# A change to a kernel

A Trainium2 kernel in raw Bass. Each change is traced through the code before it is run; then its result is given, and at the end why.

## The inputs

From the reference program:

~~~python
kernel_name = 'mk_audio_tower_d2_tok_audfeat512_r4_f5960c'
~~~

The reference program's inputs, by name, type and shape:

~~~text
x: float32 [16, 375, 128]
L0_tok_Wl: float32 [124, 128]
L0_tok_bl: float32 [124]
L0_tok_bias: float32 [128]
L0_tok_Wc: float32 [512, 128, 31]
L0_tok_bc: float32 [512]
L0_tok_W2: float32 [128, 512]
L0_tok_b2: float32 [128]
L0_attn_gamma: float32 [128]
L0_attn_beta: float32 [128]
L0_attn_w_qkv: float32 [1536, 128]
L0_attn_b_qkv: float32 [1536]
L0_attn_w_pos: float32 [512, 128]
L0_attn_w_out: float32 [128, 512]
L0_attn_b_out: float32 [128]
L0_attn_u_bias: float32 [8, 64]
L0_attn_v_bias: float32 [8, 64]
L0_ffn_gate_w: float32 [8, 128]
L0_ffn_w1: float32 [8, 256, 128]
L0_ffn_w2: float32 [8, 128, 256]
L0_ffn_sg_gate: float32 [256, 128]
L0_ffn_sg_up: float32 [256, 128]
L0_ffn_sg_down: float32 [128, 256]
L1_attn_w_in: float32 [384, 128]
L1_attn_b_in: float32 [384]
L1_attn_w_out: float32 [128, 128]
L1_attn_b_out: float32 [128]
L1_ffn_gate_w: float32 [64, 128]
L1_ffn_gate_b: float32 [64]
L1_ffn_w1: float32 [64, 128, 64]
L1_ffn_w3: float32 [64, 128, 64]
L1_ffn_w2: float32 [64, 64, 128]
~~~

## The kernel

This version passes the check below. Parts that the changes do not touch are left out, as marked.

~~~python
from contextlib import ExitStack
import numpy as np
import concourse.bass as bass
from concourse import mybir
F32 = mybir.dt.float32
F16 = mybir.dt.float16
BF16 = mybir.dt.bfloat16
U32 = mybir.dt.uint32
ALU = mybir.AluOpType
ACT = mybir.ActivationFunctionType
AX = mybir.AxisListType
B, T, C = 16, 375, 128
TAPS = 31
TOK = T - TAPS + 1
J = 3
A = TOK // J
# ... lines 17 to 20 left out
TW = TT + TAPS - 1
TP = TILES * TT
BROW = TW * HEADS_T
HID = 512
OC = HID // 128
H0, DH = 8, 64
E0, F0 = 8, 256
E1, F1, CAP = 64, 64, 256
# ... lines 29 to 34 stand in the diff
ALPHA = 1.6732632423543772848170429916717
LAMBDA = 1.0507009873554804934193349852946
EPS = 1e-5
UNITS = H0 * J
NE = 8
FILLS = 8
NHID = 2 * (E0 + 1)
PAIRS = H0 // 2
# ... lines 43 to 50 left out
PRODUCTS = [(0, (0, 1, 2, 3)), (2, (0, 2)), (1, (0, 1)), (4, (2, 3)), (3, (1, 3)),
            (5, (0,)), (6, (2,)), (7, (1,)), (8, (3,))]
GROUPS = [(0, 1), (2, 3), (4,), (5, 6), (7, 8)]
NPROD = len(PRODUCTS)
# ... lines 55 to 80 left out
def unit(u):
# ... lines 82 to 160 left out
    for r, use in enumerate(PROJ):
# ... lines 162 to 182 left out
    for use, t in uses:
# ... lines 184 to 189 left out
    for use, _ in uses:
# ... lines 191 to 193 left out
BANKS = 5
# ... lines 195 to 198 left out
C_USES = [("group", o, n) for o in range(OC) for n in range(len(GROUPS))] + [("w2", r) for r in range(2)]
# ... lines 200 to 221 left out
def pair_of(x):
    return x // 2 if isinstance(x, int) else Index(x.reg, x.off // 2, 1)
def parity(x):
    return (x if isinstance(x, int) else x.off) % 2
# ... lines 226 to 228 left out
        at = lambda n: back(b, -n) if have(n) else None
        self.b, self.parity = b, parity(b)
# ... lines 231 to 234 left out
        self.before = "first" if isinstance(b, int) and b == 1 else "full"
# ... lines 236 to 238 left out
def build(nc, dram, out, per):
    ctx = ExitStack()
    totals, named = {}, {}
    def sb(name, shape, dt=F32):
        return ctx.enter_context(nc.sbuf_tensor(name, shape, dt))
    class Signal:
        def __init__(self, name, each=1, by=1, primed=0):
            self.h, self.name, self.by, self.primed = ctx.enter_context(nc.semaphore(name)), name, by, primed
            self.each = each if each else per.get(name, 1)
            named[name] = self
        def at(self, b, k):
            return times(b, self.each * self.by) + (k + self.primed) * self.by
    with ctx:
        ident = sb("ident", [128, 128])
# ... lines 253 to 289 left out
        tokens = sb("tokens", [A, J])
# ... lines 291 to 375 left out
        gsum = sb("gsum", [A, J])
# ... lines 377 to 383 left out
        rows = [sb(f"rows{i}", [A, J, ROW]) for i in range(2)]
        sc = sb("sc", [A, J, E1])
# ... lines 386 to 391 left out
        mr = sb("mr", [A, J, E1])
        sel = sb("sel", [A, J, E1], BF16)
        carry = sb("carry", [A, E1])
        pos = sb("pos", [A, J, E1])
        slot_i = [sb(f"slot_i{i}", [A, J * 8], U32) for i in range(2)]
        W = [ctx.enter_context(nc.psum_tensor(f"W{i}", [128, 512], F32)) for i in range(BANKS)]
        L = ctx.enter_context(nc.psum_tensor("L", [128, 512], F32))
        Cb = [ctx.enter_context(nc.psum_tensor(f"Cb{i}", [128, 512], F32)) for i in range(2)]
        s_first = ctx.enter_context(nc.semaphore("logit_weights_loaded"))
        s_tokw = ctx.enter_context(nc.semaphore("tok_weights_loaded"))
        s_curw = ctx.enter_context(nc.semaphore("layer_weights_loaded"))
        s_stage = [ctx.enter_context(nc.semaphore(f"conv_stage_loaded{i}")) for i in range(3)]
        s_pad = ctx.enter_context(nc.semaphore("pads_zeroed"))
        s_zero = ctx.enter_context(nc.semaphore("band_zeroed"))
        s_held = ctx.enter_context(nc.semaphore("pool_held"))
        s_bandz = ctx.enter_context(nc.semaphore("band_dram_zeroed"))
        s_sum = ctx.enter_context(nc.semaphore("filter_sums_ready"))
        s_hi = ctx.enter_context(nc.semaphore("conv_hi_ready"))
        s_lo = ctx.enter_context(nc.semaphore("conv_lo_ready"))
        s_store = [ctx.enter_context(nc.semaphore(f"filters_stored{i}")) for i in range(SETUP_RING)]
        s_ident = ctx.enter_context(nc.semaphore("half_identity_ready"))
        s_set = ctx.enter_context(nc.semaphore("setup_dve_step"))
        s_pos = ctx.enter_context(nc.semaphore("setup_pos_ready"))
        s_posu = ctx.enter_context(nc.semaphore("setup_pos_used"))
        s_bias = ctx.enter_context(nc.semaphore("score_biases_ready"))
        s_off = ctx.enter_context(nc.semaphore("score_offsets_ready"))
        s_setup = ctx.enter_context(nc.semaphore("setup_done"))
        s_split = ctx.enter_context(nc.semaphore("split_weights_loaded"))
        s_whi = ctx.enter_context(nc.semaphore("layer_hi_ready"))
        s_vb = ctx.enter_context(nc.semaphore("value_bias_projected"))
        s_fill = ctx.enter_context(nc.semaphore("slots_emptied"))
# ... lines 423 to 438 left out
        xh_ready = [Signal("xh_ready"), Signal("late_xh_ready", 2), Signal("mix_xh_ready")]
# ... lines 440 to 462 left out
        y_added = Signal("y_added", E0 + 1)
# ... lines 464 to 472 left out
        step_main = Signal("dve_step_main", None)
        step_mix = Signal("dve_step_mix", None)
        step_late = Signal("dve_step_late", None)
        step_tok = Signal("dve_step_tok", None)
        rows_sent = [Signal(f"rows_sent{i}", J * 8, 16, primed=1 - i) for i in range(2)]
# ... lines 478 to 489 left out
        step_conv = Signal("dve_step_conv", None)
        step_seq = Signal("dve_step_phases", None)
# ... lines 492 to 502 left out
        def wait_freed(eng, ro, use):
# ... lines 504 to 516 left out
            sig = named[name]
            eng.wait_ge(sig.h, sig.at(back(ro.b, ago + behind), k))
# ... lines 519 to 531 left out
        filters_d = nc.dram_tensor("filters_dram", (CHUNKS, C, 2 * KT * 128), F16, kind="Internal").ap()
        band_skew = [bass.AP(tensor=band_d.tensor, offset=r * TILES * TT * BROW,
                             ap=[[BROW + HEADS_T, TT], [TT * BROW, TILES], [1, LK]]) for r in range(2)]
        band_rows = [band_d[r].rearrange("i t n -> t i n") for r in range(2)]
        first_loads = [(wlT, dram["wlT"]), (tok_bl, dram["tok_bl"].partition_broadcast(TT)),
                       (tok_mask, dram["tok_mask"])]
        tok_loads = [(ident, dram["ident"]), (tok_bias, dram["tok_bias"]), (conv_b, dram["conv_b"]),
                     (w2T, dram["w2T"]), (b2, dram["b2"].partition_broadcast(A))]
        layer_loads = [(beta, dram["beta"]),
                       (q_b, dram["q_b"]), (k_b, dram["k_b"]), (v_b, dram["v_b"]), (peT, dram["peT"]), (wposT, dram["wposT"]), (woT, dram["woT"]), (bo, dram["bo"].partition_broadcast(A)),
                       (gate0T, dram["gate0T"]), (w2eT, dram["w2eT"]),
                       (sdT, dram["sdT"]), (winT, dram["winT"]),
                       (bin_row, dram["bin_row"].partition_broadcast(A)),
                       (bo1, dram["bo1"].partition_broadcast(A)),
                       (gate1_b, dram["gate1_b"].partition_broadcast(A)), (tri_f, dram["tri"])]
        prime_loads = [(slot_base, dram["slot_base"]), (uv, dram["uv"]), (tokens, dram["tokens"]),
                       (gamma, dram["gamma"]), (kvmask, dram["kvmask"]), (wo1T, dram["wo1T"]),
                       (gate1T, dram["gate1T"]), (bin_col, dram["bin_col"])]
        def ap(x):
            return x if isinstance(x, bass.AP) else x.ap()
        areas = [area_k[:, :], qv[:, :], area_h[:, :]]
        used = [0] * 3
        def carve(area, n):
            used[area] += n
            assert used[area] <= areas[area].shape[1]
            return areas[area][:, used[area] - n:used[area]]
        e_rows = [carve(0, 2 * ROW).rearrange("p (c n) -> p c n", c=2) for _ in range(NE)]
        e_w13 = [carve(0, 2 * F1) for _ in range(NE)]
        e_w2 = [carve(0, C)[0:F1, :] for _ in range(NE)]
        e_y = [carve(1, 2 * C).rearrange("p (c n) -> p c n", c=2) for _ in range(NE)]
        e_idx = [carve(1, 2).bitcast(U32) for _ in range(NE)]
        e_xT = [carve(1, CAP) for _ in range(2)]
# ... lines 564 to 570 stand in the diff
        t_th = Signal("t_tanh", NE)
        t_s = Signal("t_step", None)
        t_h = Signal("t_h_ready", NE)
        t_yps = Signal("t_y_full", NE)
        t_y = Signal("t_y_ready", NE)
        t_out = [Signal(f"t_added{i}", 2, 16, primed=1) for i in range(NE)]
        t_sum = ctx.enter_context(nc.semaphore("sums_joined"))
        sum_rows = -(-(NTOK + CAP) // CAP) * CAP
        odd_d = nc.dram_tensor("odd_sum_dram", (sum_rows, C), F32, kind="Internal").ap()
        sums = [out, odd_d]
        up_bank = W[3:] + Cb
# ... lines 582 to 585 left out
        def filter_of(i, half):
            o, (_, phase) = i // NPROD, PRODUCTS[i % NPROD]
            if len(phase) == 4:
                return f_p
            if phase in ((0, 2), (1, 3)):
                return f_ab[:, :, phase[0] * 128:(phase[0] + 1) * 128]
            if len(phase) == 2:
                return f_cd[:, :, phase[0] * 64:phase[0] * 64 + 128]
            return phases[STAGE_OF[o]][:, :, phase[0], :]
# ... lines 595 to 597 left out
        def wait_filter(eng, i):
            o, phase = i // NPROD, PRODUCTS[i % NPROD][1]
            if len(phase) == 1:
                wait_raw(eng, o)
            else:
                eng.wait_ge(s_sum, 3 * o + (3 if phase in ((0, 1), (2, 3)) else 2))
# ... lines 604 to 608 left out
        def _(sp):
            def load_turned(tb):
                if not (isinstance(tb, int) and tb == 0):
                    sp.wait_ge(lg_full.h, lg_full.at(back(tb, 1), 1))
                src = bass.AP(tensor=xTp.tensor, offset=times(tb, C * TP), ap=[[TP, C], [1, TP]])
                sp.dma_start(x_T[:, :], src).then_inc(xT_loaded.h, 16)
            def load_windows(tb):
                if not (isinstance(tb, int) and tb == 0):
                    sp.wait_ge(tok_full.h, tok_full.at(back(tb, 1), len(TOK_USE)))
                src = bass.AP(tensor=xpad.tensor, offset=times(tb, (TP + 30) * C),
                              ap=[[C, TW], [TT * C, TILES], [1, C]])
                sp.dma_start(x_win[:, :, :], src).then_inc(xw_loaded.h, 16)
            def write_bands(tb):
                sp.wait_ge(taps_ready.h, taps_ready.at(tb, 1))
                sp.dma_start(band_skew[parity(tb)], lg[:, :, :]).then_inc(band_out.h, 16)
            def read_band(tb, t):
                if t == 0:
                    sp.wait_ge(band_out.h, band_out.at(tb, 1))
                if t >= 2:
                    sp.wait_ge(tok_full.h, tok_full.at(tb, 1 + TOK_USE.index(f"bT{t - 2}")))
                sp.dma_start(band[:, t % 2, :], band_rows[parity(tb)][:, t, :]).then_inc(band_in[t % 2].h, 16)
            load_turned(0)
            for dst, src in first_loads:
                sp.dma_start(ap(dst) if not isinstance(dst, bass.AP) else dst, src).then_inc(s_first, 16)
            sp.wait_ge(s_zero, 1)
            for rows_d in band_rows:
                for t in range(0, TILES, 2):
                    sp.dma_start(rows_d[:, t:t + 2, :], band[:, :, :]).then_inc(s_bandz, 16)
            load_windows(0)
            load_turned(1)
            for dst, src in tok_loads:
                sp.dma_start(ap(dst) if not isinstance(dst, bass.AP) else dst, src).then_inc(s_tokw, 16)
            load_turned(2)
            sp.wait_ge(s_bandz, 64)
# ... lines 643 to 664 left out
            every_batch(sp, iteration)
            def load_rows(pr, i):
                sp.dma_start(e_rows[i], slots_e[pr * NE + i]).then_inc(t_load[i].h, 16)
            def load_weights(pr, i):
                e = pr * NE + i
                sp.dma_start(e_w13[i][:, 0:F1], dram["w1e"][e]).then_inc(t_load[i].h, 16)
                sp.dma_start(e_w13[i][:, F1:], dram["w3e"][e]).then_inc(t_load[i].h, 16)
                sp.dma_start(e_w2[i], dram["w2e"][e]).then_inc(t_load[i].h, 16)
            slots_e = slots_d.rearrange("(e c p) n -> e p c n", c=2, p=128)
# ... lines 674 to 681 stand in the diff
                for i in range(NE):
                    sp.wait_ge(t_y.h, t_y.at(pr - 1, i + 1))
                    load_rows(pr, i)
                    load_weights(pr, i)
        @block.gpsimd
        def _(pool):
            pool.memset(minus_half[:, :], -0.5)
# ... lines 689 to 691 left out
            def load_raw(o):
                pool.dma_start(stage[STAGE_OF[o]][:, 0:TAPS * 128], dram["wc"][o]).then_inc(s_stage[STAGE_OF[o]], 16)
            pool.wait_ge(s_bandz, 64)
            load_raw(0)
            for sig, (dst, src) in zip(t_out, prime_loads):
                pool.dma_start(ap(dst), src).then_inc(sig.h, 16)
            pool.dma_start(out[NTOK:, :], dram["empty_slots"][:, 0:C]).then_inc(h3_stored.h, 16)
# ... lines 699 to 706 left out
            for name in "wqT", "wkT", "wvT", "w1T", "sgT", "suT":
                n = dram[name].shape[1]
                pool.dma_start(w_stage[:, at:at + n], dram[name]).then_inc(s_split, 16)
                at += n
            def empty_slots(n):
                first = n * (E1 // FILLS)
                ins = pool.dma_start(slots_d.rearrange("(e s) n -> e (s n)", e=E1)[first:first + E1 // FILLS, :],
                                     dram["empty_slots"].rearrange("s n -> (s n)").unsqueeze(0)
# ... lines 715 to 717 left out
                else:
                    ins.then_inc(rows_sent[0].h, 16)
# ... lines 720 to 733 left out
            def add_expert(f, e):
                pool.wait_ge(y_scaled.h, y_scaled.at(f, e + 1))
                pool.tensor_tensor(h1[:, :], h1[:, :], xh[2][:, :, :].rearrange("p j c -> p (j c)"), ALU.add)\
                    .then_inc(y_added.h, 1)
            def scatter(b, first, n):
                pool.wait_ge(rows_ready.h, rows_ready.at(b, 1))
                hold()
                for m in range(first, first + n):
                    pool.indirect_dma_start(
                        out=slots_d, out_offset=bass.IndirectOffsetOnAxis(ap=slot_i[parity(b)][:, m:m + 1], axis=0),
                        in_=rows[parity(b)][:, m // 8, :], in_offset=None, bounds_check=SLOTS - 1, oob_is_err=False)\
                        .then_inc(rows_sent[parity(b)].h, 16)
            SENDS = J * 8
            def iteration(ro):
# ... lines 748 to 759 left out
                if ro.send is not None:
                    store_rows(ro.send)
                    if isinstance(ro.send, int) and ro.send == 0:
                        pool.wait_ge(s_fill, 16 * (FILLS - 1))
                        pool.wait_ge(rows_sent[0].h, 16)
                        pool.wait_ge(h3_stored.h, 16)
                for e in range(E0):
# ... lines 767 to 770 left out
                    if ro.send is not None:
                        scatter(ro.send, e * SENDS // E0, SENDS // E0)
# ... lines 773 to 778 left out
                if ro.next is not None:
                    power(ro.next, 1, 0)
            power(0, 1, 0)
            every_batch(pool, iteration)
            store_rows(B - 2)
            scatter(B - 2, 0, 4)
            power(B - 1, 1, 1)
            scatter(B - 2, 4, 10)
# ... lines 787 to 793 stand in the diff
                pool.wait_ge(t_y.h, t_y.at(pr, i + 1))
                if i >= 2:
                    pool.wait_ge(t_out[i - 2].h, t_out[i - 2].at(pr, 2))
                else:
                    pool.wait_ge(t_out[i + NE - 2].h, t_out[i + NE - 2].at(pr, 0))
                hold()
                for c in range(2):
                    pool.indirect_dma_start(
                        out=sums[i % 2], out_offset=bass.IndirectOffsetOnAxis(ap=e_idx[i][:, c:c + 1], axis=0),
                        in_=e_y[i][:, c, :], in_offset=None, bounds_check=NTOK + CAP - 1, oob_is_err=True,
                        compute_op=ALU.add).then_inc(t_out[i].h, 16)
            with pool.Fori(0, E1 // NE) as pr:
                for i in range(NE):
                    add_rows(pr, i)
            for i in range(NE):
                pool.wait_ge(t_out[i].h, t_out[i].at(E1 // NE - 1, 2))
            wide = 2048
            flat = lambda x: x[0:NTOK, :].rearrange("t c -> (t c)").rearrange("(r n) -> r n", n=wide)
# ... lines 812 to 814 left out
        def _(pe):
            def mm(o, l, r, start=True, stop=True):
                return pe.matmul(o, l, r, start=start, stop=stop)
# ... lines 818 to 849 left out
            def conv(k, begin, end):
                first_pair = isinstance(k, int) and k == 0
                for n in range(begin, end):
# ... lines 853 to 857 left out
                    if n == 0 or WORK[n - 1][1] != i:
                        if GROUPS[g][0] == i:
                            at = C_USES.index(("group", o, g))
                            if at >= 2:
                                _, was, which = C_USES[at - 2]
# ... lines 863 to 899 left out
            def late(b, unit, tb):
# ... lines 901 to 903 left out
                if use == "ln3":
# ... lines 905 to 908 left out
                    else:
                        pe.wait_ge(y_ready.h, y_ready.at(B - 1, TILES))
                    pe.wait_ge(xh_ready[1].h, xh_ready[1].at(b, 1))
# ... lines 912 to 937 left out
                elif use == "ln4":
                    pe.wait_ge(xh_ready[1].h, xh_ready[1].at(b, 2))
# ... lines 940 to 952 left out
            def step(ro, use, what):
                bank, full, _ = bank_of(ro, use)
# ... lines 955 to 1035 left out
            def iteration(ro):
                if ro.a is not None:
                    pe.wait_ge(xh_ready[0].h, xh_ready[0].at(ro.a, 1))
                    step(ro, ("ln", 1), lambda w: turn(w, xh[0]))
                conv_at(ro, 0)
                if ro.f is not None:
                    pe.wait_ge(o_ready.h, o_ready.at(ro.f, PAIRS))
                    if ro.before == "first":
                        for sig, n, m in zip(w_full, W_PER, W_AT["first"][1]):
                            if n > m:
                                pe.sem_inc(sig.h, n - m)
# ... lines 1047 to 1051 left out
                for r, use in enumerate(PROJ):
# ... lines 1053 to 1055 left out
                    if ro.f is not None and r == ro.order.ln2:
                        pe.wait_ge(xh_ready[2].h, xh_ready[2].at(ro.f, 1))
# ... lines 1058 to 1098 left out
            def positions():
                pe.wait_ge(s_curw, 16 * len(layer_loads))
                pe.wait_ge(lg_taken.h, lg_taken.at(4, 1))
                for g in range(H0 // 2):
                    mm(W[g][:, 0:TOK], wposT[:, g * 128:(g + 1) * 128], peT).then_inc(s_pos, 1)
                for c in range(4):
                    last = mm(W[4][0:A, 0:C], v_b[:, c:c + 1].to_broadcast((128, A)), woT[:, c, :],
                              start=(c == 0), stop=(c == 3))
                last.then_inc(s_vb, 1)
            def score_offsets(first):
                pe.wait_ge(s_posu, PAIRS)
                for h in range(first, first + PAIRS):
# ... lines 1111 to 1113 left out
                    mm(W[h % PAIRS][0:A, 0:TOK], vmu[half, g:g + 1].to_broadcast((DH, A)), posb[g][half, :]).then_inc(s_pos, 1)
            for c in range(CHUNKS):
# ... lines 1116 to 1122 left out
                conv(0, FIRST_OF[c], FIRST_OF[c + 1])
            score_offsets(0)
            for r in range(2):
                tok_out(0, r)
            score_offsets(PAIRS)
            pe.wait_ge(s_setup, 1)
            pe.wait_ge(s_off, H0)
            pe.wait_ge(s_ident, 1)
            every_batch(pe, iteration)
            for n in range(LATE_PARTS):
# ... lines 1133 to 1141 stand in the diff
                if i >= 4:
                    pe.wait_ge(t_h.h, t_h.at(pr, i - 3))
                mm(up_bank[i % 4][0:F1, 0:CAP], e_w13[i][:, 0:F1], e_xT[i % 2])
                mm(up_bank[i % 4][0:F1, CAP:], e_w13[i][:, F1:], e_xT[i % 2]).then_inc(t_hps.h, 1)
            def expert_down(pr, i):
                pe.wait_ge(t_h.h, t_h.at(pr, i + 1))
                if i >= 2:
                    pe.wait_ge(t_y.h, t_y.at(pr, i - 1))
                for c in range(2):
                    last = mm(y_bank[i % 2][:, c * C:(c + 1) * C], e_h[i % 4][:, c * 128:(c + 1) * 128], e_w2[i])
                last.then_inc(t_yps.h, 1)
            def experts(pr, lag):
                for i in range(0, NE + lag, 2):
                    for k in i, i + 1:
                        if k < NE:
# ... lines 1157 to 1160 left out
                    for k in i, i + 1:
                        if k < NE:
                            expert_up(pr, k)
            experts(0, 2)
            with pe.Fori(1, E1 // NE) as pr:
                experts(pr, 4)
        @block.scalar
        def _(act):
# ... lines 1169 to 1171 left out
            def tok_band(tb, n):
                act.wait_ge(tok_full.h, tok_full.at(tb, 1 + n))
                t = n // 2
                if n == 0 and not (isinstance(tb, int) and tb < 2):
                    act.wait_ge(y_split.h, y_split.at(back(pair_of(tb), 1), 1))
# ... lines 1177 to 1233 left out
            def late(b, unit):
# ... lines 1235 to 1237 left out
                act.activation(sc[:, :, :], L[0:A, 0:J * E1], ACT.Exp, scale=-1.0).then_inc(gate1_exp.h, 1)
# ... lines 1239 to 1243 left out
            def scaled(ro, e):
# ... lines 1245 to 1247 left out
                else:
                    act.wait_ge(y_added.h, y_added.at(ro.f, e))
# ... lines 1250 to 1318 left out
            def copy_positions(g):
# ... lines 1320 to 1322 left out
                act.activation(posb[g], W[g][:, 0:TOK], ACT.Identity, bias=k_b[:, g:g + 1], scale=WS).then_inc(s_posu, 1)
            def copy_offsets(first):
# ... lines 1325 to 1327 left out
                for h in range(first, first + PAIRS):
                    act.wait_ge(s_pos, PAIRS + h + 1)
                    act.activation(offset_of[:, h, :], W[h % PAIRS][0:A, 0:TOK], ACT.Copy).then_inc(s_off, 1)
            tok_exp(0)
            act.wait_ge(s_tokw, 16 * len(tok_loads))
            act.activation(ident_h[:, :], ident[0:A, 0:A], ACT.Copy).then_inc(s_ident, 1)
# ... lines 1334 to 1349 left out
            for dst, src in layer_loads:
                act.dma_start(ap(dst) if not isinstance(dst, bass.AP) else dst, src).then_inc(s_curw, 16)
# ... lines 1352 to 1375 left out
            for n in range(LATE_PARTS):
                late(B - 1, n)
            def expert_xT(pr, i):
                act.wait_ge(t_xps.h, t_xps.at(pr, i + 1))
                act.activation(e_xT[i % 2], W[i % 2][:, 0:CAP], ACT.Copy).then_inc(t_xT.h, 1)
            def expert_tanh(pr, i):
                act.wait_ge(t_hps.h, t_hps.at(pr, i + 1))
                act.activation(e_th[i % 4], up_bank[i % 4][0:F1, 0:CAP], ACT.Tanh, scale=0.5).then_inc(t_th.h, 1)
            def experts(pr):
                for i in range(0, NE, 2):
# ... lines 1386 to 1390 left out
            with act.Fori(1, E1 // NE) as pr:
                experts(pr)
        @block.vector
        def _(dve):
            class Chain:
                def __init__(self, sig):
                    self.sig, self.b, self.n = sig, 0, 0
                def start(self, b):
                    self.b, self.n = b, 0
                def link(self, ins):
                    self.n += 1
# ... lines 1402 to 1409 stand in the diff
            def tok_softmax(nb, part):
                if part == 0:
                    tok.start(nb)
                    dve.wait_ge(lg_full.h, lg_full.at(nb, 1))
                    if not (isinstance(nb, int) and nb == 0):
                        dve.wait_ge(band_out.h, band_out.at(nb, 0))
                    dve.tensor_tensor(lg[:, :, :], logits_bank(nb)[0:TT, 0:TILES * LK].rearrange("p (i n) -> p i n", i=TILES),
                                      tok_mask[:, :, :], ALU.add).then_inc(lg_taken.h, 1)
                    dve.wait_ge(lg_taken.h, lg_taken.at(nb, 1))
                    tok.link(dve.tensor_reduce(flat(lmax), by_head, AX.X, ALU.max))
                elif part == 1:
                    dve.tensor_tensor(by_head, by_head, over_taps(lmax), ALU.subtract).then_inc(lg_sub.h, 1)
                elif part == 2:
                    dve.wait_ge(lg_exp.h, lg_exp.at(nb, 1))
                    tok.link(dve.tensor_reduce(flat(lsum), by_head, AX.X, ALU.add))
                    tok.link(dve.reciprocal(lsum[:, :], lsum[:, :]))
                else:
                    dve.tensor_tensor(by_head, by_head, over_taps(lsum), ALU.mult).then_inc(taps_ready.h, 1)
            def phases_of_y(k, part):
                now, later = y_phases[:, :, :, 0:ML], y_phases[:, :, :, 1:ML + 1]
                two = lambda x: x.to_broadcast((C, 2, 2, ML))
                if part == 0:
                    phase.start(k)
                    first = 2 * k if isinstance(k, int) else Index(k.reg, 2 * k.off, 2)
                    for r in range(2):
                        dve.wait_ge(y_ready.h, y_ready.at(back(first, -r), TILES))
                    dve.tensor_tensor(seq_of[1][1], now[:, 1:3], two(now[:, 3:4]), ALU.subtract)
                    dve.tensor_tensor(seq_of[2][1], later[:, 0:2], two(now[:, 3:4]), ALU.subtract)
                elif part == 1:
                    phase.link(dve.tensor_tensor(dif, y_phases[:, 0:3:2, :, 0:ML + 1],
                                                 y_phases[:, 1:2, :, 0:ML + 1].to_broadcast((C, 2, 2, ML + 1)), ALU.subtract))
# ... lines 1441 to 1510 left out
            def norm_rows(b, n, src, g):
# ... lines 1512 to 1516 left out
                ins.then_inc(xh_ready[g].h, 1)
            def split_x(dst, x, link, ready):
                link(dve.tensor_copy(dst[:, 0, :], x[:, :]))
                dve.tensor_tensor(dst[:, 1, :], x[:, :], dst[:, 0, :], ALU.subtract).then_inc(ready.h, 1)
# ... lines 1521 to 1531 left out
            def late(b, unit):
# ... lines 1533 to 1543 left out
                elif unit == 1:
                    norm_var(1, link)
                elif unit == 2:
# ... lines 1547 to 1551 left out
                elif use == "q1":
                    dve.tensor_tensor(qT1, L[:, 0:TOK].rearrange("c (j a) -> c j a", j=J),
                                      bin_col[:, :].unsqueeze(2).to_broadcast((C, J, A)), ALU.add)\
# ... lines 1555 to 1559 left out
                elif use == "kv":
                    dve.tensor_tensor(kv, L[:, 0:C], kvmask[:, :], ALU.mult).then_inc(kv_ready.h, 1)
                elif use == "g":
                    dve.tensor_copy(G, L[:, 0:C]).then_inc(g_ready.h, 1)
                    h2v = h2[:, :].rearrange("p (j c) -> p j c", j=J)
                    link(dve.tensor_tensor(h2v, h2v, bo1[:, :].unsqueeze(1).to_broadcast((A, J, C)), ALU.add))
                elif use == "out1":
                    dve.wait_ge(h3_stored.h, h3_stored.at(b, 0))
                    dve.tensor_tensor(h3[:, :], L[0:A, 0:J * C], h2[:, :], ALU.add).then_inc(h3_ready.h, 1)
                elif unit == 10:
                    dve.wait_ge(h3_ready.h, h3_ready.at(b, 1))
                    norm_sums(h3[:, :], 1, link)
                    norm_var(1, link)
                elif unit == 12:
                    if not (isinstance(b, int) and b < 2):
                        dve.wait_ge(rows_sent[parity(b)].h, rows_sent[parity(b)].at(pair_of(b), 0))
# ... lines 1576 to 1581 stand in the diff
                    link(dve.reciprocal(sc[:, :, :], sc[:, :, :]))
                    link(dve.tensor_tensor(ss3, sc[:, :, :], gate1_b[:, :].unsqueeze(1).to_broadcast((A, J, E1)), ALU.add))
                elif unit == 16:
                    dve.tensor_tensor(tlo[:, :, :], ss[:, :, 0:4], ss[:, :, 4:8], ALU.min)
                    link(dve.tensor_tensor(thi[:, :, :], ss[:, :, 0:4], ss[:, :, 4:8], ALU.max))
                    for w in (2, 1):
                        dve.tensor_tensor(tmi[:, :, 0:w], thi[:, :, 0:w], thi[:, :, w:2 * w], ALU.min)
                        link(dve.tensor_tensor(tlo[:, :, 0:w], tlo[:, :, 0:w], tlo[:, :, w:2 * w], ALU.max))
                        link(dve.tensor_tensor(thi[:, :, 0:w], thi[:, :, 0:w], thi[:, :, w:2 * w], ALU.max))
                        link(dve.tensor_tensor(tlo[:, :, 0:w], tlo[:, :, 0:w], tmi[:, :, 0:w], ALU.max))
                    link(dve.tensor_tensor(gl[:, :].unsqueeze(2), thi[:, :, 0:1], tlo[:, :, 0:1], ALU.add))
                elif unit == 17:
                    choose(gl[:, :], 4, link)
                elif unit == 18:
                    dve.tensor_scalar(gpen[:, :], chosen[:, :], 1.0, 1e30, ALU.subtract, ALU.mult)
                    link(dve.tensor_tensor(ss[:, :, :], ss[:, :, :], chosen[:, :].unsqueeze(2).to_broadcast((A, J * 8, 8)), ALU.mult))
                    link(dve.tensor_tensor(ss[:, :, :], ss[:, :, :], gpen[:, :].unsqueeze(2).to_broadcast((A, J * 8, 8)), ALU.add))
                elif unit == 19:
# ... lines 1600 to 1603 left out
                elif unit == 20:
                    hold()
                    for j in range(J):
                        ins = dve.match_replace(mr[:, j, :], top[:, j, :], ss3[:, j, :], -3e30)
                    link(ins)
                    dve.tensor_tensor(sel[:, :, :], mr[:, :, :], ss3, ALU.not_equal).then_inc(sel_ready.h, 1)
                    dve.wait_ge(sel_ready.h, sel_ready.at(b, 1))
                elif unit == 21:
# ... lines 1612 to 1631 stand in the diff
                    link(ins)
                    dve.tensor_scalar(slot_i[parity(b)][:, :], top[:, :, :].rearrange("p j k -> p (j k)"), -1.0,
                                                    float(SLOTS), ALU.mult, ALU.add).then_inc(rows_ready.h, 1)
            gl3 = gl[:, :].rearrange("p (j g) -> p j g", g=8)
            spread8 = lambda x: x[:, :].unsqueeze(2).to_broadcast((A, J, 8))
            def gate_logits(ro):
                bank = wait_full(dve, ro, ("gate0", 0))
                dve.tensor_copy(gl[:, :], bank[0:A, 0:J * E0]).then_inc(gate_taken.h, 1)
                dve.wait_ge(gate_taken.h, gate_taken.at(ro.f, 1))
                choose(gl[:, :], 2, mix.link)
                mix.link(dve.tensor_reduce(gmx[:, :], gl3, AX.X, ALU.max))
                dve.tensor_tensor(gl3, gl3, spread8(gmx), ALU.subtract).then_inc(gexp_in.h, 1)
            def gate_weights(ro):
                dve.wait_ge(gexp_out.h, gexp_out.at(ro.f, 1))
                mix.link(dve.tensor_tensor(comb[:, :], chosen[:, :], gl[:, :], ALU.mult))
                mix.link(dve.tensor_reduce(gsum[:, :], comb[:, :].rearrange("p (j g) -> p j g", g=8), AX.X, ALU.add))
                mix.link(dve.reciprocal(gsum[:, :], gsum[:, :]))
                c3 = comb[:, :].rearrange("p (j g) -> p j g", g=8)
                dve.scalar_tensor_tensor(c3, c3, 0.5 / WS, spread8(gsum), ALU.mult, ALU.mult).then_inc(comb_ready.h, 1)
                dve.wait_ge(comb_ready.h, comb_ready.at(ro.f, 1))
            def hidden(ro, n):
# ... lines 1653 to 1657 left out
                if e < E0:
                    bank = wait_full(dve, ro, ("hid", n))
                    dve.scalar_tensor_tensor(dst, th[:, n % 2, :], 1.0, bank[:, 0:TOK], ALU.add, ALU.mult)\
                        .then_inc(hid_ready.h, 1)
                else:
# ... lines 1663 to 1665 left out
                    dve.tensor_tensor(dst, bank[:, 0:TOK], sgate, ALU.mult).then_inc(hid_ready.h, 1)
# ... lines 1667 to 1673 left out
            def mixed(ro, e):
                bank = wait_full(dve, ro, ("Y", e))
                if ro.kind != "last":
                    dve.wait_ge(y_added.h, y_added.at(ro.f, E0))
# ... lines 1678 to 1682 left out
                ins.then_inc(y_added.h, 1)
                dve.wait_ge(y_added.h, y_added.at(ro.f, e + 1))
            def first_norm(b, part):
                own = h0[:, parity(b), :]
                if part == 0:
                    main.start(b)
                    dve.wait_ge(h0_ready.h, h0_ready.at(pair_of(b), parity(b) + 1))
# ... lines 1690 to 1693 left out
            def iteration(ro):
                own = h0[:, ro.parity, :]
# ... lines 1696 to 1718 left out
                for r, use in enumerate(PROJ):
# ... lines 1720 to 1724 left out
                    if ro.a is not None and r > 0 and name == "q":
                        bank = wait_full(dve, ro, ("q", n))
                        dve.wait_ge(q_hi_ready.h, q_hi_ready.at(ro.a, n + 1))
                        dve.scalar_tensor_tensor(Q[:, 1, n, :], bank[:, 0:TOK], q_b[:, n:n + 1], Q[:, 0, n, :],
                                                 ALU.add, ALU.subtract).then_inc(q_ready.h, 1)
                    name, n = PROJ[r - 2] or (None, 0)
                    if ro.a is not None and r > 1 and name == "k":
                        dve.wait_ge(k_hi_ready.h, k_hi_ready.at(ro.a, n + 1))
                        dve.tensor_tensor(K[:, 1, n, :], th[:, n % 2, :], K[:, 0, n, :], ALU.subtract).then_inc(k_ready.h, 1)
# ... lines 1734 to 1746 left out
                for s in range(STEPS):
# ... lines 1748 to 1750 left out
                    if ro.a is not None and g is not None:
# ... lines 1752 to 1755 left out
                        dve.scalar_tensor_tensor(prec_hl[:, 1, pair, :], prec[:, pair, :], CS, prec_hl[:, 0, pair, :],
                                                 ALU.mult, ALU.subtract).then_inc(prec_ready.h, 1)
# ... lines 1758 to 1776 left out
                    if ro.a is not None and g is not None:
                        dve.wait_ge(sums_spread.h, sums_spread.at(ro.a, g + 1))
                        bank = wait_full(dve, ro, ("O", g))
                        dve.tensor_tensor(OT[:, g, :], bank[:, 0:TOK], sums_b[:, :], ALU.mult).then_inc(o_ready.h, 1)
# ... lines 1781 to 1791 left out
            def split_filter(i):
                dve.wait_ge(s_hi, i + 1)
                hi, lo = (setup_tile(i)[:, x, :].rearrange("p (k n) -> p k n", k=KT) for x in range(2))
                dve.scalar_tensor_tensor(lo, filter_of(i, 1), CS, hi, ALU.mult, ALU.subtract).then_inc(s_lo, 1)
            def weights_low():
                dve.wait_ge(s_whi, 1)
                dve.scalar_tensor_tensor(w_hl[:, 1, :], w_stage, WS, w_hl[:, 0, :], ALU.mult, ALU.subtract).then_inc(s_setup, 1)
            def biases():
                dve.wait_ge(s_curw, 16 * len(layer_loads))
                for sig in t_out:
                    dve.wait_ge(sig.h, 16)
# ... lines 1803 to 1806 left out
                dve.tensor_scalar(k_b[:, :], k_b[:, :], WS, None, ALU.mult).then_inc(s_bias, 1)
# ... lines 1808 to 1865 left out
            every_batch(dve, iteration)
            for n in range(LATE_PARTS):
                late(B - 1, n)
            expert = Chain(t_s)
            def expert_h(pr, i):
                k = i % 4
                dve.wait_ge(t_th.h, t_th.at(pr, i + 1))
# ... lines 1873 to 1890 stand in the diff
                    for k in i, i + 1:
                        if k < NE:
                            expert_h(pr, k)
            experts(0, 2)
            with dve.Fori(1, E1 // NE) as pr:
                experts(pr, 4)
    return totals
def pack(i):
    f = lambda a: np.ascontiguousarray(a)
    d = {}
    x = i["x"]
    pad = (TAPS - 1) // 2
    x = np.concatenate([x, np.zeros((1, T, C), np.float32)], axis=0)
    zrow = np.zeros((B + 1, pad, C), np.float32)
    xpad = np.concatenate([zrow, x, np.zeros((B + 1, TP - T, C), np.float32), zrow], axis=1)
# ... lines 1906 to 1910 left out
    t = np.arange(TP)[:, None] + np.arange(TAPS)[None, :] - pad
    ok = (t >= 0) & (t < T)
    mask = np.where(ok, 0.0, -1e30).astype(np.float32).reshape(TILES, TT, TAPS)
    d["tok_mask"] = f(np.repeat(mask.transpose(1, 0, 2)[..., None], HEADS_T, axis=3).reshape(TT, TILES, LK))
# ... lines 1915 to 1920 left out
    wq, wk, wv = np.split(i["L0_attn_w_qkv"], 3, axis=0)
    bq, bk, bv = np.split(i["L0_attn_b_qkv"], 3)
# ... lines 1923 to 1928 left out
    d["uv"] = f(np.concatenate([by_pair(i["L0_attn_u_bias"]), by_pair(i["L0_attn_v_bias"])], axis=1))
    rel = np.arange(TOK, dtype=np.float32)[:, None] - np.arange(C, dtype=np.float32)[None, :]
    freq = np.exp(-np.arange(0, 2 * C, 2, dtype=np.float32) * np.float32(np.log(10000.0) / C)).astype(np.float32)
    angle = (rel * freq[None, :]).astype(np.float32)
    pe = np.where(np.arange(C)[None, :] % 2 == 0, np.cos(angle), np.sin(angle)).astype(np.float32)
# ... lines 1934 to 1938 left out
    d["w1T"] = f(i["L0_ffn_w1"].reshape(E0 * F0, C).T)
    d["w2eT"] = f(i["L0_ffn_w2"].transpose(0, 2, 1).reshape(E0 * 2, 128, C).transpose(1, 0, 2))
    d["sgT"], d["suT"] = f(i["L0_ffn_sg_gate"].T), f(i["L0_ffn_sg_up"].T)
    d["sdT"] = f(i["L0_ffn_sg_down"].T.reshape(2, 128, C).transpose(1, 0, 2))
    d["winT"] = f(i["L1_attn_w_in"].T)
    d["bin_col"] = f(i["L1_attn_b_in"].reshape(3, C).T)
    d["bin_row"] = f(i["L1_attn_b_in"])
    d["kvmask"] = np.kron(np.eye(8, dtype=np.float32), np.full((16, 16), 0.25, np.float32))
    d["wo1T"] = f(i["L1_attn_w_out"].T)
    d["bo1"] = f(i["L1_attn_b_out"])
    d["gate1T"] = f(i["L1_ffn_gate_w"].T)
# ... lines 1950 to 1963 stand in the diff
    import concourse.bacc as bacc
    from concourse.bass_utils import run_bass_kernel_spmd
    arrays = {f"in_{k}": v for k, v in pack({k: np.asarray(v) for k, v in inputs.items()}).items()}
    def program(per):
        nc = bacc.Bacc("TRN2", target_bir_lowering=False, num_devices=1)
        dram = {k[3:]: nc.dram_tensor(k, v.shape, F32, kind="ExternalInput").ap() for k, v in arrays.items()}
        out = nc.dram_tensor("out", (NTOK + CAP, C), F32, kind="ExternalOutput").ap()
        return nc, build(nc, dram, out, per)
    _, per = program({})
# ... lines 1973 to 1975 left out
    return result.results[0]["out"][:NTOK].reshape(B, TOK, C)
~~~

## The check

Each version is built for the chip and then run in the instruction-level simulator with its race detector on. The run must end, and the outputs must be finite and agree with the reference within bounds. A version can fail by a data race, a semaphore race, a deadlock, NaN or inf, wrong values, a read of memory that it has not written, or a refusal by the build. The simulator fills memory that was never written with NaN and refuses most reads of bytes that still belong to an earlier tile.

## Change 1, to the kernel above

~~~diff
--- before.py
+++ after.py
@@ -29,6 +29,7 @@
 NTOK = B * TOK
 ROW = C + E1 + 1
 SLOTS = E1 * CAP
+MARK = NTOK + CAP
 CS = 2048.0
 WS = 16.0
 SCORE = 64 ** -0.5 / WS ** 2
@@ -564,7 +565,24 @@
         e_th = [carve(1, CAP)[0:F1, :] for _ in range(4)]
         e_s = carve(1, CAP)[0:F1, :]
         e_h = [carve(2, CAP)[0:F1, :] for _ in range(4)]
+        e_w = [carve(2, 2) for _ in range(NE)]
+        e_mark = [carve(2, 2) for _ in range(NE)]
+        halves = lambda n: carve(2, n // 2)[0:A, :].bitcast(F16)
+        slot_no = carve(2, CAP)[0:A, :]
+        slot_no_h = halves(CAP)
+        hot = [halves(J * CAP).rearrange("p (j n) -> p j n", j=J) for _ in range(4)]
+        x_last = halves(2 * J * C).rearrange("p (x j c) -> p x j c", x=2, j=J)
+        w_last = halves(2 * J * (E1 + NE)).rearrange("p (j x e) -> p j x e", j=J, x=2)
+        place_last = carve(2, J * (E1 + NE))[0:A, :].rearrange("p (j e) -> p j e", j=J)
+        few_w = halves(J * (2 * NE + 2)).rearrange("p (j n) -> p j n", j=J)[:, :, 0:2 * NE + 1]
+        few_at = carve(2, J * NE)[0:A, :].rearrange("p (j e) -> p j e", j=J)
+        FEW = 2 * NE + 1
         t_load = [Signal(f"t_loaded{i}", 4, 16) for i in range(NE)]
+        t_slots = ctx.enter_context(nc.semaphore("slot_numbers_loaded"))
+        t_few = Signal("t_few_ready", 1)
+        t_last = Signal("t_last_batch_step", None)
+        t_hot = Signal("t_hot_ready", NE)
+        t_sel = Signal("t_row_tails_taken", NE)
         t_xps = Signal("t_x_turned", NE)
         t_xT = Signal("t_xT_ready", NE)
         t_hps = Signal("t_h_full", NE)
@@ -674,8 +692,11 @@
             sp.wait_ge(o_ready.h, o_ready.at(B - 1, PAIRS))
             for i in range(NE):
                 load_weights(0, i)
-            for sig in rows_sent:
-                sp.wait_ge(sig.h, sig.at(B // 2 - 1, J * 8))
+            sp.wait_ge(y_added.h, y_added.at(B - 1, E0 + 1))
+            sp.dma_start(slot_no, dram["slot_numbers"].partition_broadcast(A)).then_inc(t_slots, 16)
+            for b in B - 3, B - 2:
+                sig = rows_sent[parity(b)]
+                sp.wait_ge(sig.h, sig.at(pair_of(b), J * 8))
             for i in range(NE):
                 load_rows(0, i)
             with sp.Fori(1, E1 // NE) as pr:
@@ -787,7 +808,6 @@
             power(B - 1, 2, 1)
             scatter(B - 2, 14, SENDS - 14)
             store_rows(B - 1)
-            scatter(B - 1, 0, SENDS)
             pool.wait_ge(h3_stored.h, h3_stored.at(B - 1, 1))
             pool.wait_ge(t_sum, 16)
             def add_rows(pr, i):
@@ -1133,9 +1153,22 @@
                 late(B - 1, n, None)
             turn_bank, y_bank = W[0:2], [W[2], L]
             def expert_in(pr, i):
+                bank = turn_bank[i % 2]
                 pe.wait_ge(t_load[i].h, t_load[i].at(pr, 4))
+                if i >= 2 or not isinstance(pr, int):
+                    pe.wait_ge(t_sel.h, t_sel.at(pr, i - 1))
+                pe.wait_ge(t_hot.h, t_hot.at(pr, i + 1))
                 for c in range(2):
-                    last = pe.transpose(turn_bank[i % 2][:, c * 128:(c + 1) * 128], e_rows[i][:, c, 0:C], ident[:, :])
+                    tail = bank[:, CAP + c * FEW:CAP + (c + 1) * FEW]
+                    for j in range(J):
+                        mm(tail, hot[i % 4][:, j, c * 128:(c + 1) * 128], few_w[:, j, :], start=(j == 0), stop=(j == J - 1))
+                for c in range(2):
+                    x = bank[:, c * 128:(c + 1) * 128]
+                    mm(x, e_rows[i][:, c, 0:C], ident[:, :], start=True, stop=False)
+                    for j in range(J):
+                        for n in range(2):
+                            last = mm(x, x_last[:, n, j, :], hot[i % 4][:, j, c * 128:(c + 1) * 128],
+                                      start=False, stop=(j == J - 1 and n == 1))
                 last.then_inc(t_xps.h, 1)
             def expert_up(pr, i):
                 pe.wait_ge(t_xT.h, t_xT.at(pr, i + 1))
@@ -1402,8 +1435,8 @@
                     totals[self.sig.name] = max(totals.get(self.sig.name, 0), self.n)
                     ins.then_inc(self.sig.h, 1)
                     dve.wait_ge(self.sig.h, self.sig.at(self.b, self.n))
-            main, mix, late_chain, tok, conv, phase = [
-                Chain(s) for s in (step_main, step_mix, step_late, step_tok, step_conv, step_seq)]
+            main, mix, late_chain, tok, conv, phase, last_chain = [
+                Chain(s) for s in (step_main, step_mix, step_late, step_tok, step_conv, step_seq, t_last)]
             by_head = lg[:, :, :].rearrange("p i (k h) -> p i h k", h=HEADS_T)
             flat = lambda x: x[:, :].rearrange("p (i h) -> p i h", h=HEADS_T)
             over_taps = lambda x: flat(x).unsqueeze(3).to_broadcast((TT, TILES, HEADS_T, TAPS))
@@ -1576,6 +1609,16 @@
                     norm_rows(b, 2, h3[:, :], 1)
                 elif use == "ln4":
                     dve.tensor_copy(xTs[1][:, :], L[:, 0:TOK]).then_inc(xT_ready[1].h, 1)
+                    if b == B - 1:
+                        own = rows[parity(b)][:, :, 0:C]
+                        dve.wait_ge(xh_ready[1].h, xh_ready[1].at(b, 2))
+                        last_chain.start(0)
+                        last_chain.link(dve.tensor_copy(x_last[:, 0], own))
+                        dve.tensor_tensor(x_last[:, 1], own, x_last[:, 0], ALU.subtract)
+                        dve.memset(place_last[:, :, E1:], 0.0)
+                        last_chain.link(dve.memset(w_last[:, :, :, E1:], 0.0))
+                        dve.wait_ge(t_slots, 16)
+                        last_chain.link(dve.tensor_copy(slot_no_h, slot_no))
                 elif unit == 15:
                     dve.wait_ge(gate1_exp.h, gate1_exp.at(b, 1))
                     link(dve.tensor_scalar(sc[:, :, :], sc[:, :, :], 1.0, None, ALU.add))
@@ -1612,20 +1655,30 @@
                     link(dve.tensor_tensor(sc[:, :, :], sc[:, :, :], sel[:, :, :], ALU.mult))
                     link(dve.tensor_reduce(gsum[:, :], sc[:, :, :], AX.X, ALU.add))
                     link(dve.reciprocal(gsum[:, :], gsum[:, :]))
-                    dve.scalar_tensor_tensor(rows[parity(b)][:, :, C:C + E1], sc[:, :, :], 2.5,
-                                             gsum[:, :].unsqueeze(2).to_broadcast((A, J, E1)), ALU.mult, ALU.mult)
-                    link(dve.tensor_copy(rows[parity(b)][:, :, C + E1], tokens[:, :]))
-                    link(dve.tensor_scalar(tokens[:, :], tokens[:, :], float(TOK), None, ALU.add))
+                    own = rows[parity(b)][:, :, C:C + E1]
+                    ins = dve.scalar_tensor_tensor(own, sc[:, :, :], 2.5,
+                                                   gsum[:, :].unsqueeze(2).to_broadcast((A, J, E1)), ALU.mult, ALU.mult)
+                    if b == B - 1:
+                        last_chain.link(ins)
+                        last_chain.link(dve.tensor_copy(w_last[:, :, 0, 0:E1], own))
+                        last_chain.link(dve.tensor_tensor(w_last[:, :, 1, 0:E1], own, w_last[:, :, 0, 0:E1], ALU.subtract))
+                        dve.tensor_copy(few_w[:, :, 2 * NE], tokens[:, :])
+                    else:
+                        link(dve.tensor_copy(rows[parity(b)][:, :, C + E1], tokens[:, :]))
+                        link(dve.tensor_scalar(tokens[:, :], tokens[:, :], -float(TOK), None, ALU.add))
                 elif use == "count":
                     link(dve.tensor_tensor(pos[:, :, :], L[0:A, 0:J * E1].rearrange("p (j e) -> p j e", j=J),
                                            carry[:, :].unsqueeze(1).to_broadcast((A, J, E1)), ALU.add))
                     dve.tensor_tensor(carry[:, :], L[0:A, J * E1:(J + 1) * E1], carry[:, :], ALU.add)\
                         .then_inc(counted.h, 1)
                     link(dve.scalar_tensor_tensor(mr[:, :, :], pos[:, :, :], float(CAP), sel[:, :, :], ALU.is_lt, ALU.mult))
+                    if b == B - 1:
+                        last_chain.link(dve.scalar_tensor_tensor(place_last[:, :, 0:E1], pos[:, :, :], 1.0, mr[:, :, :], ALU.add, ALU.mult))
+                        return
                     link(dve.tensor_tensor(pos[:, :, :], slot_base[:, :].unsqueeze(1).to_broadcast((A, J, E1)), pos[:, :, :],
                                            ALU.subtract))
                     link(dve.tensor_tensor(pos[:, :, :], pos[:, :, :], mr[:, :, :], ALU.mult))
-                elif unit == 23:
+                elif unit == 23 and b != B - 1:
                     hold()
                     for j in range(J):
                         ins = dve.max(top[:, j, :], pos[:, j, :])
@@ -1873,18 +1926,49 @@
                 expert.link(dve.scalar_tensor_tensor(e_s, e_th[k], 1.0, up_bank[k][0:F1, 0:CAP], ALU.add, ALU.mult))
                 dve.tensor_tensor(e_h[k], up_bank[k][0:F1, CAP:], e_s, ALU.mult).then_inc(t_h.h, 1)
                 dve.wait_ge(t_h.h, t_h.at(pr, i + 1))
+            def expert_few(pr):
+                ids = bass.ds(pr * NE, NE)
+                dve.tensor_copy(few_w[:, :, 0:2 * NE].rearrange("p j (x e) -> p j x e", x=2), w_last[:, :, :, ids])
+                dve.tensor_copy(few_at, place_last[:, :, ids]).then_inc(t_few.h, 1)
+                dve.wait_ge(t_few.h, t_few.at(pr, 1))
+            def expert_hot(pr, i):
+                if i >= 4 or not isinstance(pr, int):
+                    dve.wait_ge(t_xps.h, t_xps.at(pr, i - 3))
+                for j in range(J):
+                    n = i % NE
+                    ins = dve.tensor_scalar(hot[i % 4][:, j, :], slot_no_h, few_at[:, j, n:n + 1], None, ALU.is_equal)
+                ins.then_inc(t_hot.h, 1)
+            def expert_tail(pr, i):
+                dve.wait_ge(t_xps.h, t_xps.at(pr, i + 1))
+                tails = (W[0], W[1])[i % 2][:, CAP:CAP + 2 * FEW].rearrange("p (c n) -> p c n", c=2)
+                expert.link(dve.tensor_reduce(e_w[i], tails[:, :, i:2 * NE:NE], AX.X, ALU.add))
+                w = e_rows[i][:, :, bass.ds(pr * NE + (C + i), 1)]
+                dve.tensor_tensor(e_w[i].unsqueeze(2), e_w[i].unsqueeze(2), w, ALU.add)
+                dve.tensor_tensor(e_mark[i], tails[:, :, 2 * NE], e_rows[i][:, :, C + E1], ALU.max).then_inc(t_sel.h, 1)
             def expert_y(pr, i):
+                dve.wait_ge(t_sel.h, t_sel.at(pr, i + 1))
                 dve.wait_ge(t_out[i].h, t_out[i].at(pr, 0))
                 dve.wait_ge(t_yps.h, t_yps.at(pr, i + 1))
-                dve.tensor_copy(e_idx[i], e_rows[i][:, :, C + E1])
+                dve.tensor_scalar(e_idx[i], e_mark[i], -1.0, float(MARK), ALU.mult, ALU.add)
                 y = (W[2], L)[i % 2]
                 for c in range(2):
-                    w = e_rows[i][:, c, bass.ds(pr * NE + (C + i), 1)]
-                    ins = dve.tensor_scalar(e_y[i][:, c, :], y[:, c * C:(c + 1) * C], w, 0.5, ALU.mult, ALU.mult)
+                    ins = dve.tensor_scalar(e_y[i][:, c, :], y[:, c * C:(c + 1) * C], e_w[i][:, c:c + 1], 0.5, ALU.mult, ALU.mult)
                 ins.then_inc(t_y.h, 1)
             def experts(pr, lag):
                 expert.start(pr)
+                if isinstance(pr, int):
+                    expert_few(pr)
+                    for k in range(2):
+                        expert_hot(pr, k)
                 for i in range(0, NE + lag, 2):
+                    for k in i, i + 1:
+                        if k < NE:
+                            expert_tail(pr, k)
+                    for k in i + 2, i + 3:
+                        if k == NE:
+                            expert_few(pr + 1)
+                        if k < NE + 2:
+                            expert_hot(pr, k)
                     for k in i - lag, i - lag + 1:
                         if k >= 0:
                             expert_y(pr, k)
@@ -1950,14 +2034,15 @@
     d["gate1_b"] = f(i["L1_ffn_gate_b"])
     d["w1e"], d["w3e"], d["w2e"] = f(i["L1_ffn_w1"]), f(i["L1_ffn_w3"]), f(i["L1_ffn_w2"])
     d["slot_base"] = np.broadcast_to(SLOTS - CAP * np.arange(E1, dtype=np.float32), (A, E1)).copy()
-    d["tokens"] = (np.arange(A)[:, None] * J + np.arange(J)[None, :]).astype(np.float32)
+    d["tokens"] = (MARK - np.arange(A)[:, None] * J - np.arange(J)[None, :]).astype(np.float32)
     a = np.arange(A)
     tri = np.stack([a[:, None] < a[None, :], a[:, None] <= a[None, :], np.ones((A, A), bool)], axis=1)
     d["tri"] = tri.astype(np.float32)
     d["ident"] = np.eye(128, dtype=np.float32)
     empty = np.zeros((CAP, ROW), np.float32)
-    empty[:, C + E1] = NTOK + np.arange(CAP)
+    empty[:, C + E1] = MARK - NTOK - np.arange(CAP)
     d["empty_slots"] = empty
+    d["slot_numbers"] = np.arange(1, CAP + 1, dtype=np.float32)
     d["zero_rows"] = np.zeros(-(-(NTOK + CAP) // CAP) * CAP // 128 * C, np.float32)
     return d
 def kernel(**inputs):
~~~

### Trace

1. The hunks in order.
 - Constants: `MARK = NTOK + CAP` = 5520 + 256 = 5776.
 - Carving: from area 2 (`area_h`) come `e_w`, `e_mark`, `slot_no`, `slot_no_h`, four `hot`, `x_last`, `w_last`, `place_last`, `few_w`, `few_at`. New semaphores: `t_slots`, `t_few`, `t_last`, `t_hot`, `t_sel`.
 - SP: loads `slot_no`, and waits for the sends of batches 13 and 14 only.
 - Pool: `scatter(B - 1, ...)` goes.
 - PE: `expert_in` writes tails in W[0]/W[1] columns 256..289, then x in columns 0..255 by matmuls.
 - DVE: `late` has last-batch branches; tokens count down; `expert_few`, `expert_hot`, `expert_tail` are new; `expert_y` reads `e_w` and `e_mark`.
 - Host: `tokens` and `empty` are reversed, and `slot_numbers` is new.

2. Space in area 2, in fp32 columns: 1024 (`e_h`) + 16 + 16 + 256 + 128 + 4*384 + 384 + 216 + 216 + 27 + 24 = 3843. `carve` asserts this against `area_h`, whose shape is left out. The total cannot be compared.

3. Is `area_h` free when `slot_no` and `x_last` are written, before `late` ends? SP waits `y_added.at(B - 1, E0 + 1)`, the last mixing step of the last batch. DVE reaches `late(B - 1, n)` after `mixed`, which waits for each Y bank. If the area holds the hidden activations, as its name suggests, PE has finished reading them. Late scratch is used in iterations where hidden data is live, so sharing would already clash. The declarations are left out; the printed lines show no clash.

4. Token numbers. A token t carries 5776 - t, at least 257. Empty slot s carries 256 - s, between 1 and 256. `ALU.max` therefore picks a token over an empty mark, and `-1.0 * mark + MARK` gives t or 5520 + s. The highest index is 5775, equal to `bounds_check=NTOK + CAP - 1`. Batch 15 has tokens 5175..5519, marks 601..257, all exact in fp16 `few_w`. Earlier marks stay fp32. `tokens` loses 345 per batch, 15 times before batch 15. Closed.

5. Slots. The old slot was CAP*e + pos, so pos is zero-based. `place_last = (pos + 1) * mr` gives 1..256, or 0 when not selected or over capacity. `slot_no_h` is 1..256, exact in fp16. Zero matches nothing. `w_last` and `place_last` have 72 columns with 64..71 zeroed, so `expert_few(8)`, reached from the last trip as `pr + 1`, reads written padding.

6. Who writes the new operands before their reads? `x_last[:, 0]` is linked after `xh_ready[1].at(b, 2)`. `x_last[:, 1]` precedes linked memsets and copies; VectorE is strict FIFO in the Trainium skill (TensorE page), and PE sees it only after a later `t_hot`. `own` weights are linked, then hi, then lo. `few_w[:, :, 2 * NE]` is copied before the linked operations of `count`. `few_at` is read as a pointer scalar only after `t_few`. No stale read found.

7. Last batch on the chains. `late_chain` makes fewer links, but its own n counts only those made. `last_chain.start(0)` runs once and n continues. In `count`, `counted` is incremented before `return`. `rows_ready` is not incremented for batch 15; its printed waiter was the removed scatter. `rows_sent` now needs (1: pair 6, 24) and (0: pair 7, 24), both produced by scatters of batches 13 and 14. The unit-12 wait for batch 15, `rows_sent[1].at(7, 0)`, equals the first of these.

8. PSUM groups in `expert_in`. Tail c=0 starts, ends; tail c=1 starts, ends; x c=0 starts and accumulates six fp16 matmuls; x c=1 likewise. Each start clears the bits of the bank, but no earlier group is still open, and data remains. Tail shape is [128, 17]: hot [115, 128] against few_w [115, 17]. x is [128, 128]: rows turned by the identity plus x_last [115, 128] times hot. Empty slots contribute zero rows. Values are right.

9. `t_hot` counts. Trip 0 makes `hot` for k = 0, 1 and then 2..9: ten. Later trips make eight, k = 2..9. PE waits 8*pr + i + 1. At pr=1, i=0 needs 9, made in trip 0. Ring reuse: `hot[0]` for k=8 waits `t_xps.at(pr, 5)`, covering expert 4. At pr=1, k=2 the wait is 8 - 1 = 7, covering expert 6 of trip 0. Both correct.

10. `few_w` overwrite. `expert_few(pr + 1)` comes at i=6, after `expert_tail(pr, 7)` waited `t_xps` for expert 7. PE has read `few_w` for the trip. `t_few` reaches pr + 2 against `at(pr + 1, 1)` = pr + 2. Closed.

11. Bank reuse and deadlock. PE at i waits `t_sel.at(pr, i - 1)`, the tail of i - 2; at pr=1, i=0 that is 7, expert 6. The ACT read of x for i - 2 was awaited in `expert_up`. DVE step 4 does tails 4 and 5, needing hot counts 5 and 6, made at step 2. PE does in(4), in(5), needing tails 2 and 3, from DVE step 2. The later y waits are for downs that PE issues after those ins. Part of PE `experts` is left out, but no cycle shows. Last steps, i=8 and 10, only drain y.

12. `e_rows` reload waits `t_y`, and y waits `t_sel`, so tails have read weights and marks. `expert.link` occurs 16 times per trip (8 tails, 8 h) in both trip 0 and the loop, so `t_step` keeps its stride. `tails[:, :, i:2 * NE:NE]` has two elements, hi and lo.

13. Does anything order ACT and DVE on W[i % 2]? `expert_xT` reads columns 0..255 after `t_xps.at(pr, i + 1)`; `expert_tail` reads 256..289 after the same value. Nothing orders them. The Trainium skill (PSUM page) says two engines reading one bank and quadrant at once raise `PSUM_COLLISION`, reads against reads included. The concern stands on silicon. No byte is shared and neither access writes, so an ordinary memory race does not arise; whether the detector treats two reads as a bank conflict is not settled by the code.

14. Weighing. Values, counts, rings and lifetimes close. The riskiest new access that closes is the overwrite of `few_w`, closed by `dve.wait_ge(t_xps.h, t_xps.at(pr, i + 1))`. The one open risk is the unordered read pair of step 13, which would be a bank conflict if reads are counted. The forecast is a pass, with that conflict as the main alternative.

Verdict before the run: it passes the check (chance of passing: 66 in 100).

### Result

The version failed with a data race.

~~~text
PsumBankConflict: PSUM bank conflict (core 0): Activation READ(W0) and the earlier DVE READ(W0) both use PSUM bank 0, partitions 0-31, and nothing orders them: the earlier instruction is DVE instruction #4148 and engine Activation is only synchronized with DVE instructions through #4144.
Prior Instruction I-33512 : DVE TensorReduce wait:S[t_x_turned]>=1 out=[dt.float32@area_h_set+1024:[[4830, 128], [1, 2]]] in=[dt.float32@W0_set+256:[[512, 128], [17, 2], [8, 2]]] op=AluOpType.add axis=AxisListType.X  update:S[t_step]++1
Current Instruction I-25642 : ACT Activation wait:S[t_x_turned]>=1 out=[dt.float32@qv_set+2064:[[4096, 128], [1, 256]]] in=[dt.float32@W0_set:[[512, 128], [1, 256]], 0, 1, 0] func=ActivationFunctionType.Copy  update:S[t_xT_ready]++1
~~~

## Trying a fix

Step 13 found this: DVE's `TensorReduce` of `W0_set+256` (#4148) and Activation's copy of `W0_set` both wait only `t_x_turned`>=1, and Activation is synchronized through #4144. `expert_tail` must wait for `t_xT`, the copy's completion; delaying `expert_xT` instead would lengthen the path to `expert_up`.

~~~diff
--- before.py
+++ after.py
@@ -1941,4 +1941,5 @@
             def expert_tail(pr, i):
                 dve.wait_ge(t_xps.h, t_xps.at(pr, i + 1))
+                dve.wait_ge(t_xT.h, t_xT.at(pr, i + 1))
                 tails = (W[0], W[1])[i % 2][:, CAP:CAP + 2 * FEW].rearrange("p (c n) -> p c n", c=2)
                 expert.link(dve.tensor_reduce(e_w[i], tails[:, :, i:2 * NE:NE], AX.X, ALU.add))
~~~

The tail of expert i now follows its Activation copy. The next copy from that bank follows `t_xps`, whose matmuls waited `t_sel`, so both directions are ordered. `t_xT` makes NE increments a trip, matching the count. `expert_h` in the same step already depended on these copies, so a new deadlock is unlikely, though parts of the `experts` loops are left out. A later fault hidden by the early stop is the main risk. Chance of passing: 85 in 100.

The patched version passed the check.

The run confirms that the added `t_xT` wait removes the conflict under this check; the patched version was not run on a chip. It cures the fault and keeps the whole change. The kept `t_xps` wait is now redundant, because ACT reaches `t_xT` only after `t_xps`. What it gives up is the overlap of `expert_tail` with ACT's Copy of the same bank. The printed lines show no second place to mend.

## Why change 1 failed

The deciding rule is the one on the Trainium skill's PSUM page: two engines on one bank and quadrant must be ordered, reads against reads included. In the passing kernel the printed DVE code of this phase did not read W[0] or W[1]; only ACT did, after PE. The skill gives overlapping ScalarE and VectorE reads as raising `PSUM_COLLISION` and mostly returning wrong data, so on a chip an overlap of the two reads can give wrong data and end the run with an error; near the edge of the overlap the data can be wrong without the error.

The trace in hindsight. Step 13 found the exact pair and cited the rule, then set it aside: "neither access writes, so an ordinary memory race does not arise; whether the detector treats two reads as a bank conflict is not settled by the code". The rule it had just cited goes by bank, not by byte, and it was enough to forecast a failure. Step 14 then ranked an unclosed fault below a pass.

Step 2 left the space total open. Its sum of 3843 is right, and the message's row stride of 4830 for `area_h` shows that it fits. The pass of the patched version agrees with the closures of steps 4 to 12.

To carry over. When a change lets a second engine read or write a PSUM bank and quadrant that another engine already accesses, look for something that orders the two accesses; a shared wait on the producer does not order two readers, even for disjoint columns.
